# A change to a kernel

A Trainium2 kernel in raw Bass. Each change is traced through the code before it is run; then its result is given, and at the end why.

## The inputs

From the reference program:

~~~python
kernel_name = 'mk_early_fusion_d1_tok_img256_r4_fdeaf4'
~~~

The reference program's inputs, by name, type and shape:

~~~text
x: float32 [8, 64, 128, 64]
txt: float32 [8, 32, 64]
L0_tok_W: float32 [64, 1152]
L0_attn_w_qkv: float32 [192, 64]
L0_attn_w_proj: float32 [64, 64]
L0_attn_b_proj: float32 [64]
L0_ffn_gate_w: float32 [64, 8]
L0_ffn_gate_b: float32 [8]
L0_ffn_W1: float32 [8, 64, 128]
L0_ffn_b1: float32 [8, 128]
L0_ffn_W2: float32 [8, 128, 64]
L0_ffn_b2: float32 [8, 64]
~~~

## The kernel

This version passes the check below. Parts that the changes do not touch are left out, as marked.

~~~python
from contextlib import ExitStack
import concourse.bass as bass
from concourse import mybir
F32 = mybir.dt.float32
BF16 = mybir.dt.bfloat16
I32 = mybir.dt.int32
ALU = mybir.AluOpType
ACT = mybir.ActivationFunctionType
AX = mybir.AxisListType
P = 128
B, C, T, V = 8, 64, 128, 64
TXT = 32
D = 64
PATCH, STRIDE = 16, 8
NPATCH = T // STRIDE
NFREQ = PATCH // 2 + 1
IMG = V * NPATCH
L = IMG + TXT
H, DH = 4, 16
E, HID = 8, 128
PAIRS = B // 2
CH = L // 3
NCH = 3
QTP = IMG // P + 1
LP = QTP * P
KT = IMG // P
HALF = IMG // 2
SCALE = float(DH) ** -0.5
EPS = 1e-5
ROWS = 6 * DH
UNITS = NCH * (1 + KT * H)
GROUPS = NCH * KT
QT = H * KT
MAXU = 2 * QT + 2 + NCH
PARTS = [(0, 0), (0, 1), (1, 0), (0, 2), (1, 1), (2, 0)]
C_ID, C_CENTRE, C_MEAN, C_DEN, C_FOLD, C_DFT, C_ORDER, C_TAIL = 0, 128, 256, 384, 512, 576, 592, 600
C_COLS = 632
AT_VALUES = [0, 3]
AT_RECIP = 5
AT_FINISH = [15, 18, 21, 24, 27, 30]
AT_EMBED = [list(range(32, 47, 2)), list(range(48, 63, 2))]
AT_TOKENISE = [AT_EMBED[0][-1], AT_EMBED[1][-1], 65, 67, 69, 71, 74, 77, 79, 81]
FIRST_MAX = 14
AT_SHIFT = FIRST_MAX + 71
AT_PROJECT = {"odd": [34, 37, 40], "even": [88, 91, 94]}
EARLY_PROJECT = [4, 7, 10]
EARLY_VALUES = [13, 16]
EARLY_EMBED = [list(range(20, 35, 2)), list(range(36, 51, 2))]
EARLY_TOKENISE = [EARLY_EMBED[0][-1], EARLY_EMBED[1][-1], 51, 52, 54, 56, 58, 61, 63, 65]
PV_LAG = 2 * H
N_SETUP = 11
SHIFT_DMAS = 3
N_FFN = 8
PRESETS = 21
USES = {"tokenise": 10, "project": 3, "values": 2, "shift": 1, "finish": 6}
def build(nc, x, txt, tok_w, w_qkv, w_proj, b_proj, gate_w, gate_b, w1, b1, w2, b2, consts, out):
    with ExitStack() as ctx:
        def sb(name, shape, dt=F32):
            return ctx.enter_context(nc.sbuf_tensor(name, shape, dt))
        def bank(name):
            return ctx.enter_context(nc.psum_tensor(name, [P, 512], F32))
        def sem(name):
            return ctx.enter_context(nc.semaphore(name))
        cw_dram = nc.dram_tensor("gates_by_expert", [E, B * L], F32, kind="Internal").ap()
# ... lines 65 to 75 left out
        projT = sb("projT", [P, D])
        proj_bias = sb("proj_bias", [P, 1])
        gate_sb = sb("gate_sb", [P, E])
        gate_bias = sb("gate_bias", [P, E])
        w1_sb = sb("w1_sb", [P, E, HID])
        w01, w10, w20 = [sb(name, [P, E, HID], BF16) for name in ("w01", "w10", "w20")]
        w2_sb = sb("w2_sb", [P, E, D])
        biases = sb("biases", [P, E + E // 2])
        b1_sb, b2_sb = biases[:, 0:E], biases[:, E:E + E // 2]
        bias_in = sb("bias_in", [E + E // 2, P])
        tok_m = sb("tok_m", [P, 8, D])
        h2_all = sb("h2_all", [P, PAIRS, L])
        xc = sb("xc", [P, L])
        sq = sb("sq", [P, L])
        xn = sb("xn", [P, L])
        roots = sb("roots", [P, 2 * KT + 2])
        root_work = sb("root_work", [P, 2, 2 * KT + 2])
        qk_part = x_part = [sb(f"part{i}", [P, L], BF16) for i in range(3)]
        x_rest = sq
        TILES = 2 * KT + 2
        gate_pair = sb("gate_pair", [P, 2, E])
        logits = sb("logits", [P, TILES, E])
        gate_e = sb("gate_e", [P, TILES, E])
        rest = sb("rest", [P, TILES, E])
        hit = sb("hit", [P, TILES, E])
# ... lines 101 to 104 left out
        cw_tail = sb("cw_tail", [2 * E, TXT])
        banks = [bank(f"bank{i}") for i in range(8)]
        score_bank = banks[0:3]
        o_bank = banks[3]
        max_bank = banks[4:7]
        side_bank = banks[7]
        setup_loaded = sem("setup_loaded")
        ffn_loaded = sem("ffn_loaded")
# ... lines 113 to 121 left out
        h_stored = sem("h_stored")
# ... lines 123 to 134 left out
        exp_done = sem("exp_done")
        pv_done = sem("pv_done")
        o_ready = sem("o_ready")
        o_free = sem("o_free")
        den_moved = sem("den_moved")
        recip_done = sem("recip_done")
        recip_moved = sem("recip_moved")
        on_ready = sem("on_ready")
        norm_full = sem("norm_full")
        norm_read = sem("norm_read")
        x_part0 = sem("x_part0")
        x_split = sem("x_split")
        x_stacked = sem("x_stacked")
        gate_step = sem("gate_step")
        gate_exp = sem("gate_exp")
        cw_stored = sem("cw_stored")
        cw_loaded = [sem("cw_loaded0"), sem("cw_loaded1")]
        h2_loaded = [sem("h2_loaded0"), sem("h2_loaded1")]
        hid_full = sem("hid_full")
        gelu_done = sem("gelu_done")
        y_full = sem("y_full")
        y_read = sem("y_read")
        summed = sem("summed")
        out_full = sem("out_full")
        out_read = sem("out_read")
        out_stored = sem("out_stored")
        zeroed = sem("zeroed")
        phase1 = ExitStack()
        def sb1(name, shape, dt=F32):
            return phase1.enter_context(nc.sbuf_tensor(name, shape, dt))
        xt = [sb1(f"x{i}", [P, NPATCH + 1, 4, V]) for i in range(2)]
        text_in = sb1("text_in", [TXT, 2, D])
        h_new = sb1("h_new", [P, L])
        h_res = sb1("h_res", [P, L])
        qk_rest = sb1("qk_rest", [P, L])
        qs = [sb1(f"q_stack{i}", [P, H, LP], BF16) for i in range(2)]
        ks = [sb1(f"k_stack{i}", [P, H, LP], BF16) for i in range(2)]
        v_tiles = [sb1(f"v_tiles{i}", [P, KT, H, 32]) for i in range(2)]
        v_tail = [sb1(f"v_tail{i}", [P, P]) for i in range(2)]
        max_parts = sb1("max_parts", [P, QT, 3])
        max_tail = sb1("max_tail", [P, NCH])
        negm = sb1("negm", [P, 2, P])
        m_part = sb1("m_part", [H * QTP, 3, P], BF16)
        m_rest = sb1("m_rest", [H * QTP, P])
        probs = sb1("probs", [P, 3, H, CH])
        tok_in = probs[0:2 * NFREQ, :, :, :].rearrange("r i h l -> r (i h l)")[:, 0:D * C]\
            .rearrange("r (d c) -> r d c", c=C)
        probs_tail = [sb1(f"probs_tail{i}", [P, CH]) for i in range(NCH)]
        ot = [sb1(f"heads_out{i}", [P, L]) for i in range(2)]
        den = sb1("den", [P, H * L // P])
        recip_rows = sb1("recip_rows", [P, L])
        recip = sb1("recip", [P, L])
        on = sb1("on", [P, L])
        g_values0 = USES["tokenise"] + USES["project"]
        g_project1 = g_values0 + USES["values"]
        g_values1 = g_project1 + USES["project"]
        g_tokenise1 = g_values1 + USES["values"]
        g_shift0 = g_tokenise1 + USES["tokenise"]
        g_slot0 = g_shift0 + 1
        per_slot = USES["values"] + USES["finish"] + USES["shift"] + USES["project"]
        g_slot1 = g_slot0 + USES["shift"] + USES["project"]
        per_round = 2 * per_slot + USES["tokenise"]
        def slot_plan(odd, q):
            return (2 * q + 1, g_slot1 + per_round * q) if odd else (2 * q + 2, g_slot1 + per_slot + per_round * q)
        def side_steps(u, stages, b, par, q, g):
            ahead = q + 1 if par else q + 2
            order = []
            if u == 0:
                for i in range(2):
                    if "maxima" in stages:
                        order.append(("stack", i, b + 1, 1 - par, q + 1, g))
                    if "finish" in stages:
                        order.append(("spread", i, b - 1, 1 - par, q, g))
            if u == AT_RECIP and "finish" in stages:
                order.append(("recip", 0, b - 1, 1 - par, q, g))
            if u == 0 and "load" in stages:
                order.append(("load", 0, None, None, q + 2, g))
            for stage, at, t, tpar, pair in (("values", AT_VALUES, b + 1, 1 - par, q + 1),
                                             ("finish", AT_FINISH, b - 1, 1 - par, q),
                                             ("tokenise", AT_TOKENISE, None, None, q + 2),
                                             ("project", AT_PROJECT["odd"] if par else [], b + 2, par, ahead),
                                             ("shift", [AT_SHIFT], b + 1, 1 - par, q + 1),
                                             ("project", [] if par else AT_PROJECT["even"], b + 2, par, ahead)):
                if stage in stages:
                    if u in at:
                        order.append((stage, at.index(u), t, tpar, pair, g))
                    if stage == "tokenise":
                        for i in range(2):
                            if u in AT_EMBED[i][:-1]:
                                order.append(("embed", (i, AT_EMBED[i].index(u)), None, None, pair, g))
                    if at:
                        g = g + USES[stage]
            if "maxima" in stages and FIRST_MAX <= u < FIRST_MAX + MAXU:
                order.append(("maxima", u - FIRST_MAX, b + 1, 1 - par, q + 1, g))
            return order
        FIRST_NORM = {10: [("centre", 0)], 12: [("centre", 1)], 14: [("centre", 2)], 18: [("roots", 0)],
# ... lines 231 to 234 left out
        NEXT = ("values", "maxima", "shift")
        BESIDE = {0: ("maxima", "shift", "project"), "odd": NEXT + ("load", "project", "finish"),
                  "even": NEXT + ("project", "finish", "tokenise"), 5: NEXT + ("project", "finish"),
                  6: NEXT + ("finish",), 7: ("finish",)}
        def run_phase1(eng, attend_unit, side, after_slot, norm_step=None):
            def slot(b, par, q, g, stages):
                for u in range(UNITS):
                    attend_unit(b, par, u, g)
                    for step in side_steps(u, stages, b, par, q, g):
                        side(*step)
                    if isinstance(b, int) and b == B - 1 and norm_step:
                        for name, i in FIRST_NORM.get(u, []):
                            norm_step(eng, name, i, 0)
                after_slot(b, par)
            for i in range(USES["tokenise"]):
                for j in range(7 if i < 2 else 0):
                    side("embed", (i, j), None, None, 0, 0)
                side("tokenise", i, None, None, 0, 0)
            for i in range(USES["project"]):
                side("project", i, 0, 0, 0, USES["tokenise"])
            for i in range(2):
                side("stack", i, 0, 0, 0, 0)
            for i in range(USES["values"]):
                side("values", i, 0, 0, 0, g_values0)
            for u in range(MAXU):
                side("maxima", u, 0, 0, 0, g_project1)
                if u in EARLY_PROJECT:
                    side("project", EARLY_PROJECT.index(u), 1, 1, 0, g_project1)
                if u in EARLY_VALUES:
                    side("values", EARLY_VALUES.index(u), 1, 1, 0, g_values1)
                for i, at in enumerate(EARLY_TOKENISE):
                    if i < 2 and u in EARLY_EMBED[i][:-1]:
                        side("embed", (i, EARLY_EMBED[i].index(u)), None, None, 1, g_tokenise1)
                    if u == at:
                        side("tokenise", i, None, None, 1, g_tokenise1)
            side("shift", 0, 0, 0, 0, g_shift0)
            slot(0, 0, -1, g_slot0, BESIDE[0])
            with eng.Fori(0, 2) as q:
                b, g = slot_plan(True, q)
                slot(b, 1, q, g, BESIDE["odd"])
                b, g = slot_plan(False, q)
                slot(b, 0, q, g, BESIDE["even"])
            b, g = slot_plan(True, 2)
            slot(b, 1, 2, g, BESIDE[5])
            slot(6, 0, 2, g + per_slot, BESIDE[6])
            g7 = g + 2 * per_slot - USES["project"]
            slot(7, 1, 3, g7, BESIDE[7])
            for stage, i in (("spread", 0), ("recip", 0), ("spread", 1)):
                side(stage, i, 7, 1, 3, g7)
            for i in range(USES["finish"]):
                side("finish", i, 7, 1, 3, g7 + USES["finish"])
        def at_least(eng, s, value):
            if not isinstance(value, int) or value > 0:
                eng.wait_ge(s, value)
        def in_prologue(g):
            return isinstance(g, int) and g < g_values0
        def step_bank(i, g):
            return banks[(g + i) % 8] if in_prologue(g) else side_bank
        def all_free(i, g):
            return in_prologue(g) and g + i in (1, 2, 4, 5, 8, 9, 11, 12)
        def full(eng, i, g):
            eng.wait_ge(side_full, g + i + 1)
            return step_bank(i, g)
        def freed(eng, i, g):
            at_least(eng, side_free, g + i + 1)
        X_DMAS = 9
        ROOT_STEPS = 12
        chunk = [slice(c * CH, (c + 1) * CH) for c in range(NCH)]
        NORM_TILES = [slice(P * t, min(P * t + P, L)) for t in range(KT + 1)]
        WIDE = 3 * P
        wide = [slice(WIDE * i, min(WIDE * i + WIDE, L)) for i in range(NCH)]
        def token_variances(bank, squares):
            for t, tokens in enumerate(NORM_TILES):
                rows = slice(0, tokens.stop - tokens.start)
                last = nc.tensor.matmul(bank[rows, 2 * t:2 * t + 2], squares[:, tokens], mean[:, 0:P:D],
                                        start=True, stop=True)
            return last
        def inverse_roots(dve, y, work, bank, done, n):
            v, t = work[:, 0, :], work[:, 1, :]
            base = ROOT_STEPS * n
            full, tail = slice(0, 2 * KT), slice(2 * KT, 2 * KT + 2)
            nc.vector.tensor_scalar(v[:, full], bank[:, full], EPS, None, ALU.add).then_inc(done, 1)
            nc.vector.tensor_scalar(v[0:TXT, tail], bank[0:TXT, tail], EPS, None, ALU.add).then_inc(done, 1)
# ... lines 318 to 322 left out
            for newton in range(3):
# ... lines 324 to 331 left out
                    last.then_inc(done, 1)
                step += 3
            return last
        def spread_roots(bank, roots, i):
            for t in range(3 * i, 3 * i + 3):
                tokens = NORM_TILES[t]
                n = tokens.stop - tokens.start
                for bp in range(2):
                    last = nc.tensor.matmul(bank[D * bp:D * bp + D, tokens.start - WIDE * i:tokens.stop - WIDE * i],
                                            roots[0:n, 2 * t + bp:2 * t + bp + 1].broadcast_to([n, D]),
                                            ident[0:n, 0:n], start=True, stop=True)
            return last
        X_STACKS = 8
        KPB = NCH * E
        YPB = KPB // 2
        NORM_FILLS = 2 * NCH + 3
        ROOTS, GATES, TURN = NCH, 2 * NCH + 1, 2 * NCH + 2
        CHOICE = 17
        order = cst[:, C_ORDER:C_ORDER + E]
        def norm_bank(p, fill):
            return banks[4 + fill % 3] if isinstance(p, int) and p == 0 else banks[7]
        def over_slots(ap):
            return ap.unsqueeze(1).broadcast_to([P, TILES, E])
        def over_experts(ap):
            return ap.broadcast_to([P, TILES, E])
        def norm_scalar(act, name, i, p):
            if name == "centre":
                if i == 0:
                    at_least(act, x_split, 3 * p)
                act.wait_ge(norm_full, NORM_FILLS * p + i + 1)
                src = norm_bank(p, i)[:, 0:CH]
                nc.scalar.activation(xc[:, chunk[i]], src, ACT.Copy)
                nc.scalar.activation(sq[:, chunk[i]], src, ACT.Square).then_inc(norm_read, 1)
            elif name == "gates":
                act.wait_ge(norm_read, NORM_FILLS * p + GATES)
                at_least(act, x_stacked, 16 * X_STACKS * p)
                nc.scalar.activation(x_part[0][:, :], xn[:, :], ACT.Copy).then_inc(x_part0, 1)
            elif (name, i) == ("choose", 1):
                act.wait_ge(gate_step, CHOICE * p + 2)
                nc.scalar.activation(gate_e[:, :, :], gate_e[:, :, :], ACT.Exp).then_inc(gate_exp, 1)
        v = nc.vector
        lg = logits[:, :, :]
        CHOOSE = [
            lambda: v.tensor_reduce(top[:, :, :], lg, AX.X, ALU.max),
            lambda: v.tensor_tensor(gate_e[:, :, :], lg, over_experts(top[:, :, :]), ALU.subtract),
            lambda: v.tensor_tensor(hit[:, :, :], lg, over_experts(top[:, :, :]), ALU.is_equal),
            lambda: v.tensor_tensor(hit[:, :, :], hit[:, :, :], over_slots(order), ALU.mult),
            lambda: v.tensor_reduce(top[:, :, :], hit[:, :, :], AX.X, ALU.max),
# ... lines 380 to 393 left out
        def norm_vector(dve, name, i, p):
            if name == "centre" and isinstance(p, int) and p == 0:
                if i == 0:
# ... lines 397 to 400 left out
                    for bp in range(2):
                        rows = slice(D * bp, D * bp + D)
                        v.tensor_copy(gate_pair[rows, bp, :], gate_sb[rows, :]).then_inc(zeroed, 1)
            elif name == "roots":
                dve.wait_ge(norm_full, NORM_FILLS * p + ROOTS + 1)
# ... lines 406 to 432 left out
            elif name == "split":
# ... lines 434 to 436 left out
                elif i == 1:
                    dve.wait_ge(x_split, 3 * p + 1)
                    ins = v.tensor_copy(x_part[1][:, :], x_rest[:, :])
                else:
                    dve.wait_ge(x_split, 3 * p + 2)
                    ins = v.tensor_tensor(x_part[2][:, :], x_rest[:, :], x_part[1][:, :], ALU.subtract)
                ins.then_inc(x_split, 1)
            elif name == "turn":
                dve.wait_ge(norm_full, NORM_FILLS * p + TURN + 1)
                at_least(dve, cw_stored, 16 * 3 * p)
                bank = norm_bank(p, TURN)
                v.tensor_copy(cw_t[:, :], bank[:, 0:P])
                v.tensor_copy(cw_tail[:, :], bank[0:2 * E, P:P + TXT]).then_inc(norm_read, 1)
        def norm_tensor(pe, name, i, p):
            fill = {"centre": i, "roots": ROOTS, "scale": ROOTS + 1 + i, "gates": GATES, "turn": TURN}.get(name)
            if fill is None:
                return
            bank = norm_bank(p, fill)
            if not (isinstance(p, int) and p == 0 and name in ("centre", "scale") and i > 0):
                at_least(pe, norm_read, NORM_FILLS * p + fill)
            if name == "centre":
                if i == 0:
                    if isinstance(p, int) and p == 0:
                        pe.wait_ge(h_stored, 16)
                    at_least(pe, out_read, 2 * p - 3)
                last = nc.tensor.matmul(bank[:, 0:CH], centre,
                                        h2_all[:, bass.ds(p, 1), chunk[i]].rearrange("p o l -> p (o l)"),
                                        start=True, stop=True)
            elif name == "roots":
                last = token_variances(bank, sq)
            elif name == "scale":
                last = spread_roots(bank, roots, i)
            elif name == "gates":
                pe.wait_ge(zeroed, 4)
                at_least(pe, out_read, 2 * p - 2)
                for t in range(KT):
                    nc.tensor.matmul(bank[:, 2 * E * t:2 * E * t + 2 * E], xn[:, P * t:P * t + P],
                                     gate_pair[:, :, :].rearrange("p b e -> p (b e)"), start=True, stop=True)
                last = nc.tensor.matmul(bank[0:TXT, P:P + 2 * E], xn[:, IMG:L],
                                        gate_pair[:, :, :].rearrange("p b e -> p (b e)"), start=True, stop=True)
            else:
                pe.wait_ge(gate_step, CHOICE * (p + 1))
                nc.tensor.transpose(bank[:, 0:P], hit[:, 0:2 * KT, :].rearrange("p t e -> p (t e)"), ident)
# ... lines 480 to 483 left out
        def store_gates(sp, p):
            sp.wait_ge(norm_read, NORM_FILLS * (p + 1))
            for bp in range(2):
                first = L * (2 * p + bp)
                sp.dma_start(cw_dram[:, first:first + IMG].rearrange("e (t j) -> t e j", t=KT),
                             cw_t[D * bp:D * bp + D, :]).then_inc(cw_stored, 16)
            sp.dma_start(cw_dram.rearrange("e (b l) -> b e l", b=B)[2 * p:2 * p + 2, :, IMG:L], cw_tail[:, :])\
              .then_inc(cw_stored, 16)
            sp.wait_ge(cw_stored, 16 * 3 * (p + 1))
        with nc.Block() as block:
            @block.sync
            def _(sp):
                def load_x(pair):
                    for bp in range(2):
                        src = x[bass.ds(2 * pair + bp, 1)].rearrange("o c t v -> (o c) t v")
                        for th in range(2):
                            part = slice(C * th, C * th + C)
                            sp.dma_start(xt[bp][part, 0:NPATCH, :, :],
                                         src.rearrange("c (j h t) v -> h c j t v", h=2, t=4)[th])\
                              .then_inc(x_loaded, 16)
                            sp.dma_start(xt[bp][part, NPATCH, :, :],
                                         src[:, T - 1:T, :].broadcast_to([C, 4, V])).then_inc(x_loaded, 16)
                    sp.dma_start(text_in[:, :, :], txt[bass.ds(2 * pair, 2)].rearrange("b t d -> t b d"))\
                      .then_inc(x_loaded, 16)
# ... lines 508 to 514 left out
                for half in range(2):
                    sp.dma_start(v_in[:, half, :], w_qkv[2 * D:3 * D, :]).then_inc(setup_loaded, 16)
                sp.dma_start(bias_in[0:E, :], b1).then_inc(setup_loaded, 16)
                sp.dma_start(bias_in[E:E + E // 2, :], b2.rearrange("(k o) n -> k (o n)", o=2))\
# ... lines 519 to 522 left out
                for half in range(2):
                    rows = slice(D * half, D * half + D)
                    sp.dma_start(proj_bias[rows, :], b_proj.rearrange("(n o) -> n o", o=1)).then_inc(ffn_loaded, 16)
                    sp.dma_start(gate_sb[rows, :], gate_w).then_inc(ffn_loaded, 16)
                    sp.dma_start(w1_sb[rows, :, :], w1.rearrange("e c n -> c e n")).then_inc(ffn_loaded, 16)
                sp.dma_start(gate_bias[:, :], gate_b.rearrange("(o e) -> o e", o=1).broadcast_to([P, E]))\
                  .then_inc(ffn_loaded, 16)
                sp.dma_start(w2_sb[:, :, :], w2.rearrange("e n c -> n e c")).then_inc(ffn_loaded, 16)
                def stack_parts(par, products):
                    for n in products:
                        a, k = PARTS[n]
                        rows = slice(DH * n, DH * n + DH)
                        sp.dma_start(qs[par][rows, :, 0:L], qk_part[a][0:D, :]).then_inc(stacked, 16)
                        sp.dma_start(ks[par][rows, :, 0:L], qk_part[k][D:P, :]).then_inc(stacked, 16)
                def attend_unit(b, par, u, g):
                    pass
                def side(stage, i, t, par, pair, g):
                    if (stage, i) == ("spread", 0):
                        sp.wait_ge(o_free, NCH * (t + 1))
                        sp.dma_start(den[:, :], ot[par][DH:P:32, :]).then_inc(den_moved, 16)
                    elif stage == "spread":
                        sp.wait_ge(recip_done, t + 1)
                        sp.dma_start(recip_rows[DH:P:32, :], den[:, :]).then_inc(recip_moved, 16)
                    elif (stage, i) == ("stack", 0):
                        attended, split = UNITS * (t - 1), NCH * (t + 1)
                        at_least(sp, scores_ready, attended)
                        sp.wait_ge(part1_done, split)
                        sp.wait_ge(part2_done, split)
                        sp.wait_ge(part3_done, split)
                        stack_parts(par, range(3))
                    elif stage == "stack":
                        stack_parts(par, range(3, 6))
                    elif stage == "shift":
                        sp.wait_ge(shift_step, 3 * (t + 1))
                        for n in range(3):
                            row = slice(ROWS + n, ROWS + n + 1)
                            sp.dma_start(qs[par][row, :, :], m_part[:, n, :]).then_inc(shifted, 16)
                    elif stage == "load":
                        sp.wait_ge(side_free, g)
                        load_x(pair)
                    elif stage == "tokenise" and isinstance(pair, int) and pair == 0 and i == 2:
                        sp.wait_ge(side_full, 3)
                        load_x(1)
                    elif stage == "tokenise" and isinstance(pair, int) and pair == 0 and i == 3:
                        freed(sp, 2, g)
                        sp.dma_start(h_res[:, :], h_new[:, :]).then_inc(h_copied, 16)
                    elif stage == "finish" and i == 5 and par == 1:
                        freed(sp, 5, g)
                        sp.dma_start(h2_all[:, bass.ds(pair, 1), :].rearrange("p o l -> p (o l)"), h_res[:, :])\
                          .then_inc(h_stored, 16)
                        sp.wait_ge(h_stored, 16 * (pair + 1))
                        if not (isinstance(t, int) and t == B - 1):
                            sp.dma_start(h_res[:, :], h_new[:, :]).then_inc(h_copied, 16)
                run_phase1(nc.sync, attend_unit, side, lambda b, par: None,
                           lambda eng, name, i, p: store_gates(sp, p) if name == "turn" else None)
                sp.wait_ge(ffn_loaded, 16 * N_FFN)
            @block.gpsimd
            def _(pool):
                def side(stage, i, t, par, pair, g):
                    if stage == "project":
                        pool.wait_ge(part2_done, NCH * t + i + 1)
                        at_least(pool, stacked, 16 * 12 * t)
                        nc.gpsimd.tensor_tensor(qk_part[2][:, chunk[i]], qk_rest[:, chunk[i]], qk_part[1][:, chunk[i]],
                                                ALU.subtract).then_inc(part3_done, 1)
                    elif stage == "finish" and i % 2 == 0:
                        freed(pool, i, g)
                        c = i // 2
                        nc.gpsimd.tensor_tensor(on[:, chunk[c]], ot[par][:, chunk[c]], recip[:, chunk[c]], ALU.mult)\
                          .then_inc(on_ready, 1)
                run_phase1(nc.gpsimd, lambda b, par, u, g: None, side, lambda b, par: None)
            @block.scalar
            def _(act):
                act.wait_ge(setup_psum, 1)
                nc.scalar.activation(qkT[:, :], banks[0][:, 0:P], ACT.Copy)
                act.wait_ge(preset, 2)
                for i in range(2):
                    rows = slice(D * i, D * i + D)
                    nc.scalar.activation(vT[rows, i, :], banks[0][rows, P:P + D], ACT.Copy)
                nc.scalar.activation(biases[:, :], banks[0][:, 2 * P:2 * P + E + E // 2], ACT.Copy)
                nc.scalar.activation(projT[:, :], banks[0][:, P + D:P + 2 * D], ACT.Copy).then_inc(setup_done, 1)
                def evacuate_o(b, par, qc):
                    act.wait_ge(o_ready, NCH * b + qc + 1)
                    nc.scalar.activation(ot[par][:, chunk[qc]], o_bank[:, 0:CH], ACT.Copy).then_inc(o_free, 1)
                def attend_unit(b, par, u, g):
                    qc, r = divmod(u, 1 + KT * H)
                    act.wait_ge(scores_ready, UNITS * b + u + 1)
                    src = score_bank[u % 3][:, 0:CH]
                    if r == 0:
                        nc.scalar.activation(probs_tail[qc][:, :], src, ACT.Exp, scale=SCALE).then_inc(exp_done, 1)
                        return
                    kt, h = divmod(r - 1, H)
                    group = KT * qc + kt
                    if h == 0:
                        at_least(act, pv_done, GROUPS * b + group - 2)
                    nc.scalar.activation(probs[:, group % 3, h, :], src, ACT.Exp, scale=SCALE).then_inc(exp_done, 1)
                    if r == 6 and qc > 0:
                        evacuate_o(b, par, qc - 1)
                def side(stage, i, t, par, pair, g):
                    if stage == "project":
                        bank = full(act, i, g)
                        at_least(act, stacked, 16 * 12 * t)
                        nc.scalar.activation(qk_part[0][:, chunk[i]], bank[:, 0:CH], ACT.Copy).then_inc(part1_done, 1)
                    elif stage == "values":
                        bank = full(act, i, g)
                        if i == 0:
                            nc.scalar.activation(v_tiles[par][:, :, :, 0:DH].rearrange("p k h d -> p (k h) d"),
                                                 bank[:, :].rearrange("p (k d) -> p k d", d=DH), ACT.Copy)\
                              .then_inc(side_free, 1)
                        else:
                            for h in range(H):
                                rows = slice(32 * h, 32 * h + 32)
                                last = nc.scalar.activation(v_tail[par][rows, 32 * h:32 * h + DH], bank[rows, 0:DH], ACT.Copy)
                            last.then_inc(side_free, 1)
                    elif stage == "tokenise" and i in (0, 2):
                        bank = full(act, i, g)
                        at_least(act, h_copied, 16 * pair)
                        cols, n = (slice(0, HALF), HALF) if i == 0 else (slice(IMG, L), TXT)
                        nc.scalar.activation(h_new[:, cols], bank[:, 0:n], ACT.Copy).then_inc(side_free, 1)
                    elif stage == "tokenise" and 3 <= i < 6:
                        c = i - 3
                        bank = full(act, i, g)
                        nc.scalar.activation(xc[:, chunk[c]], bank[:, 0:CH], ACT.Copy)
                        nc.scalar.activation(sq[:, chunk[c]], bank[:, 0:CH], ACT.Square).then_inc(side_free, 1)
                    elif stage == "finish" and i % 2 == 0:
                        bank = full(act, i, g)
                        nc.scalar.activation(recip[:, chunk[i // 2]], bank[:, 0:CH], ACT.Copy).then_inc(side_free, 1)
                run_phase1(nc.scalar, attend_unit, side, lambda b, par: evacuate_o(b, par, NCH - 1), norm_scalar)
            @block.vector
            def _(dve):
# ... lines 652 to 667 left out
                nc.vector.tensor_copy(tok_m[:, :, :].rearrange("p k d -> p d k"),
                                      banks[1][:, :].rearrange("p (d k) -> p d k", k=8)).then_inc(setup_done, 1)
                def side(stage, i, t, par, pair, g):
                    if stage == "recip":
                        dve.wait_ge(den_moved, 16 * (t + 1))
# ... lines 673 to 724 left out
                    elif stage == "tokenise" and i == 6:
                        inverse_roots(dve, roots[:, :], root_work, full(dve, i, g), roots_step, pair).then_inc(side_free, 1)
                    elif stage == "tokenise" and i > 6:
                        bank, tokens = full(dve, i, g), wide[i - 7]
                        nc.vector.tensor_tensor(xn[:, tokens], xc[:, tokens], bank[:, 0:tokens.stop - tokens.start],
                                                ALU.mult).then_inc(side_free, 1)
                    elif stage == "finish":
                        c = i // 2
                        if i % 2 == 1:
                            bank = full(dve, i, g)
                            rows = slice(D * par, D * par + D)
                            dve.wait_ge(h_copied, 16 * (pair + 1))
                            dve.wait_ge(ffn_loaded, 16 * N_FFN)
                            nc.vector.scalar_tensor_tensor(out=h_res[rows, chunk[c]], in0=bank[rows, 0:CH],
# ... lines 739 to 760 left out
            def _(pe):
# ... lines 762 to 791 left out
                def attend_unit(b, par, u, g):
# ... lines 793 to 807 left out
                    if chunk_of >= 0 and step % H == 0 and step < H * KT:
                        heads_times_v(b, par, KT * chunk_of + step // H, g)
                def embed(bank, half, part):
                    next_block, t4 = divmod(part, 4)
                    first = NPATCH // 2 * half + next_block
                    for bp in range(2):
                        last = nc.tensor.matmul(bank[D * bp:D * bp + D, :], tok_m[:, part, :],
                                                xt[bp][:, first:first + NPATCH // 2, t4, :],
                                                start=(part == 0), stop=(part == 7), skip_group_check=True)
                    return last
                def side(stage, i, t, par, pair, g):
                    rows = None if par is None else slice(D * par, D * par + D)
                    if stage == "maxima":
# ... lines 821 to 842 left out
                    if stage == "embed":
                        half, part = i
                        if part == 0:
                            if half == 0:
                                pe.wait_ge(x_loaded, 16 * X_DMAS * (pair + 1))
                            if not all_free(half, g):
                                freed(pe, half - 1, g)
# ... lines 850 to 898 left out
        x01 = sb("x01", [P, B, L], BF16)
        x02 = sb("x02", [P, B, L], BF16)
# ... lines 901 to 907 left out
        AT_NORM = {0: [("centre", 0)], 1: [("centre", 1)], 2: [("centre", 2)],
# ... lines 909 to 912 left out
        FOLD_LAST, FOLD_FIRST = 8, 20
        def run_phase2(eng, product, norm_step, fold_batch, step_first=False):
            def pair(n):
                ends = isinstance(n, int) and n == PAIRS - 1
                for m in range(2 * YPB):
                    bp, place = divmod(m, YPB)
                    c, k = divmod(place, 4)
                    if not step_first:
                        product(2 * n + bp, bp, c, k, n)
                    for name, i in [] if ends else AT_NORM.get(m, []):
                        norm_step(eng, name, i, n + 1)
                    if step_first:
                        product(2 * n + bp, bp, c, k, n)
                    if m == FOLD_LAST and not (isinstance(n, int) and n == 0):
                        fold_batch(2 * n - 1, 1, NORM_FILLS * (n + 1) + (0 if ends else GATES))
                    if m == FOLD_FIRST:
                        fold_batch(2 * n, 0, NORM_FILLS * (n + 1) + (0 if ends else NORM_FILLS))
            pair(0)
            with eng.Fori(1, PAIRS - 1) as n:
                pair(n)
            pair(PAIRS - 1)
        with nc.Block() as block:
            @block.sync
            def _(sp):
                def stack(p):
                    sp.wait_ge(x_split, 3 * p + 3)
                    for bp in range(2):
                        rows = slice(D * bp, D * bp + D)
                        for half, to, part in ((0, x01, 0), (1, x01, 1), (0, x02, 0), (1, x02, 2)):
                            sp.dma_start(to[D * half:D * half + D, 2 * p + bp, :], x_part[part][rows, :])\
                              .then_inc(x_stacked, 16)
                def load_gates(b):
                    at_least(sp, y_read, YPB * (b - 1))
                    for o in range(2):
                        src = cw_dram.rearrange("(k o) (b l) -> o b k l", o=2, b=B)[o, b]
                        sp.dma_start(cwb[b % 2][D * o:D * o + D, :, :],
                                     src.unsqueeze(0).broadcast_to([D, E // 2, L])).then_inc(cw_loaded[b % 2], 16)
                def load_h2(b):
                    rows = slice(D * (b % 2), D * (b % 2) + D)
                    sp.dma_start(h2[b % 2][:, :], h2_all[rows, b // 2, :]).then_inc(h2_loaded[b % 2], 16)
                def store(b):
                    sp.wait_ge(out_read, b + 1)
                    rows = out[b, 0:IMG, :].rearrange("(v t o) c -> o v t c", t=KT, o=2)
                    for o in range(2):
                        sp.dma_start(rows[o], outs[b % 2][V * o:V * o + V, :, :]).then_inc(out_stored, 16)
                    sp.dma_start(out[b, IMG:L, :], out_tail[b % 2][:, :]).then_inc(out_stored, 16)
                    sp.wait_ge(out_stored, 16 * 3 * (b + 1))
                    if b + 2 < B:
                        load_h2(b + 2)
                for b in range(2):
                    load_h2(b)
                stack(0)
                load_gates(0)
                for n in range(PAIRS):
                    load_gates(2 * n + 1)
                    if n > 0:
                        store(2 * n - 1)
                    if n + 1 < PAIRS:
                        stack(n + 1)
                        store_gates(sp, n + 1)
                        load_gates(2 * n + 2)
                    store(2 * n)
                store(B - 1)
            @block.gpsimd
            def _(pool):
                def product(b, bp, c, k, n):
                    if k == 0:
                        return
                    dst = acc[:, bp, chunk[c]]
                    first = YPB * b + 4 * c
                    if (c, k) == (0, 1):
                        at_least(pool, out_full, b - 1)
                    at_least(pool, summed, first + k - 1)
                    pool.wait_ge(y_read, first + k + 1)
                    nc.gpsimd.tensor_tensor(dst, prod[:, 0, :] if k == 1 else dst, prod[:, k, :], ALU.add)\
                      .then_inc(summed, 1)
                    if k == 3:
                        if c == 0:
                            pool.wait_ge(h2_loaded[bp], 16 * (n + 1))
                        pool.wait_ge(summed, first + 3)
                        nc.gpsimd.tensor_tensor(acc[0:D, bp, chunk[c]], acc[0:D, bp, chunk[c]], h2[bp][:, chunk[c]],
                                                ALU.add).then_inc(summed, 1)
                run_phase2(nc.gpsimd, product, lambda eng, name, i, p: None, lambda b, bp, fills: None, step_first=True)
            @block.scalar
            def _(act):
                def product(b, bp, c, k, n):
                    for e in (2 * k, 2 * k + 1):
                        act.wait_ge(hid_full, KPB * b + E * c + e + 1)
                        at_least(act, y_full, YPB * b + (E * c + e) // 2 - 1)
                        nc.scalar.activation(hid[:, e % 4, :], banks[e % 4][:, 0:CH], ACT.Gelu,
                                             bias=b1_sb[:, e:e + 1]).then_inc(gelu_done, 1)
                def evacuate_out(b, bp, fills):
                    act.wait_ge(out_full, b + 1)
                    nc.scalar.activation(outs[bp][:, :, :].rearrange("p t c -> p (t c)"), banks[6][:, :], ACT.Copy)
                    nc.scalar.activation(out_tail[bp][:, :], banks[7][0:TXT, 0:D], ACT.Copy).then_inc(out_read, 1)
                run_phase2(nc.scalar, product, norm_scalar, evacuate_out)
                evacuate_out(B - 1, 1, 0)
            @block.vector
            def _(dve):
                def product(b, bp, c, k, n):
                    if (c, k) == (0, 0):
                        dve.wait_ge(cw_loaded[bp], 16 * 2 * (n + 1))
                    dve.wait_ge(y_full, YPB * b + 4 * c + k + 1)
                    at_least(dve, summed, YPB * b + 4 * (c - 1) + max(k, 1))
                    nc.vector.scalar_tensor_tensor(out=prod[:, k, :], in0=banks[4 + k % 2][:, 0:CH], scalar=b2_sb[:, k:k + 1],
                                           in1=cwb[bp][:, k, chunk[c]], op0=ALU.add, op1=ALU.mult).then_inc(y_read, 1)
                run_phase2(nc.vector, product, norm_vector, lambda b, bp, fills: None, step_first=True)
            @block.tensor
            def _(pe):
                def experts_out(b, bp, c, k):
                    pe.wait_ge(gelu_done, KPB * b + E * c + 2 * k + 2)
                    at_least(pe, y_read, YPB * b + 4 * c + k - 1)
                    for o in range(2):
                        e = 2 * k + o
                        last = nc.tensor.matmul(banks[4 + k % 2][D * o:D * o + D, 0:CH], w2_sb[:, e, :],
                                                hid[:, e % 4, :], start=True, stop=True)
                    last.then_inc(y_full, 1)
                def product(b, bp, c, k, n):
                    if (bp, c, k) == (0, 0, 0):
                        pe.wait_ge(x_stacked, 16 * X_STACKS * (n + 1))
                        if isinstance(n, int) and n == 0:
                            pe.wait_ge(w_split, 7)
                    for e in (2 * k, 2 * k + 1):
                        at_least(pe, gelu_done, KPB * b + E * c + e - 3)
                        for i, (w, xs) in enumerate(((w01, x01), (w10, x01), (w20, x02))):
                            last = nc.tensor.matmul(banks[e % 4][:, 0:CH], w[:, e, :],
                                                    xs[:, bass.ds(b, 1), chunk[c]].rearrange("p o l -> p (o l)"),
                                                    start=(i == 0), stop=(i == 2))
                        last.then_inc(hid_full, 1)
                    if k > 0:
                        experts_out(b, bp, c, k - 1)
                    elif c > 0:
                        experts_out(b, bp, c - 1, 3)
                    elif bp > 0 or not (isinstance(n, int) and n == 0):
                        experts_out(b - 1, 1 - bp, NCH - 1, 3)
                def fold_batch(b, bp, fills):
                    pe.wait_ge(norm_read, fills)
                    at_least(pe, out_read, b)
                    pe.wait_ge(summed, YPB * (b + 1))
                    for t in range(KT):
                        nc.tensor.matmul(banks[6][:, D * t:D * t + D], acc[:, bp, P * t:P * t + P], fold,
                                         start=True, stop=True)
                    nc.tensor.matmul(banks[7][0:TXT, 0:D], acc[:, bp, IMG:L], fold, start=True, stop=True)\
                      .then_inc(out_full, 1)
                run_phase2(nc.tensor, product, norm_tensor, fold_batch)
                experts_out(B - 1, 1, NCH - 1, 3)
                fold_batch(B - 1, 1, NORM_FILLS * PAIRS)
# ... lines 1060 to 1076 left out
_INS = ["x", "txt", "L0_tok_W", "L0_attn_w_qkv", "L0_attn_w_proj", "L0_attn_b_proj", "L0_ffn_gate_w",
        "L0_ffn_gate_b", "L0_ffn_W1", "L0_ffn_b1", "L0_ffn_W2", "L0_ffn_b2"]
def kernel(**inputs):
    import numpy as np
    import concourse.bacc as bacc
    from concourse.bass_utils import run_bass_kernel_spmd
    nc = bacc.Bacc("TRN2", target_bir_lowering=False, num_devices=1)
    arrays = {f"in_{name}": np.ascontiguousarray(inputs[name]) for name in _INS}
    arrays["in_constants"] = constants()
    args = [nc.dram_tensor(n, a.shape, mybir.dt.from_np(a.dtype), kind="ExternalInput").ap() for n, a in arrays.items()]
    out = nc.dram_tensor("out_0", (B, L, D), F32, kind="ExternalOutput").ap()
    build(nc, *args, out)
    return run_bass_kernel_spmd(nc, [arrays], core_ids=[0]).results[0]["out_0"]
~~~

## The check

Each version is built for the chip and then run in the instruction-level simulator with its race detector on. The run must end, and the outputs must be finite and agree with the reference within bounds. A version can fail by a data race, a semaphore race, a deadlock, NaN or inf, wrong values, a read of memory that it has not written, or a refusal by the build. The simulator fills memory that was never written with NaN and refuses most reads of bytes that still belong to an earlier tile.

## Change 1, to the kernel above

~~~diff
--- before.py
+++ after.py
@@ -85,6 +85,7 @@
         bias_in = sb("bias_in", [E + E // 2, P])
         tok_m = sb("tok_m", [P, 8, D])
         h2_all = sb("h2_all", [P, PAIRS, L])
+        h_res = sb("h_res", [P, L])
         xc = sb("xc", [P, L])
         sq = sb("sq", [P, L])
         xn = sb("xn", [P, L])
@@ -165,7 +166,6 @@
         xt = [sb1(f"x{i}", [P, NPATCH + 1, 4, V]) for i in range(2)]
         text_in = sb1("text_in", [TXT, 2, D])
         h_new = sb1("h_new", [P, L])
-        h_res = sb1("h_res", [P, L])
         qk_rest = sb1("qk_rest", [P, L])
         qs = [sb1(f"q_stack{i}", [P, H, LP], BF16) for i in range(2)]
         ks = [sb1(f"k_stack{i}", [P, H, LP], BF16) for i in range(2)]
@@ -194,6 +194,7 @@
         per_slot = USES["values"] + USES["finish"] + USES["shift"] + USES["project"]
         g_slot1 = g_slot0 + USES["shift"] + USES["project"]
         per_round = 2 * per_slot + USES["tokenise"]
+        g_epilogue = g_slot1 + 2 * per_round + 2 * per_slot - USES["project"] + USES["finish"]
         def slot_plan(odd, q):
             return (2 * q + 1, g_slot1 + per_round * q) if odd else (2 * q + 2, g_slot1 + per_slot + per_round * q)
         def side_steps(u, stages, b, par, q, g):
@@ -282,16 +283,19 @@
             for stage, i in (("spread", 0), ("recip", 0), ("spread", 1)):
                 side(stage, i, 7, 1, 3, g7)
             for i in range(USES["finish"]):
-                side("finish", i, 7, 1, 3, g7 + USES["finish"])
+                side("finish", i, 7, 1, 3, g_epilogue)
+            assert g_epilogue == g7 + USES["finish"]
         def at_least(eng, s, value):
             if not isinstance(value, int) or value > 0:
                 eng.wait_ge(s, value)
         def in_prologue(g):
             return isinstance(g, int) and g < g_values0
+        def in_epilogue(g):
+            return isinstance(g, int) and g == g_epilogue
         def step_bank(i, g):
-            return banks[(g + i) % 8] if in_prologue(g) else side_bank
+            return banks[(g + i) % 8] if in_prologue(g) else banks[i] if in_epilogue(g) else side_bank
         def all_free(i, g):
-            return in_prologue(g) and g + i in (1, 2, 4, 5, 8, 9, 11, 12)
+            return in_prologue(g) and g + i in (1, 2, 4, 5, 8, 9, 11, 12) or in_epilogue(g) and i in (2, 4)
         def full(eng, i, g):
             eng.wait_ge(side_full, g + i + 1)
             return step_bank(i, g)
@@ -341,7 +345,7 @@
                                             roots[0:n, 2 * t + bp:2 * t + bp + 1].broadcast_to([n, D]),
                                             ident[0:n, 0:n], start=True, stop=True)
             return last
-        X_STACKS = 8
+        X_STACKS = 4
         KPB = NCH * E
         YPB = KPB // 2
         NORM_FILLS = 2 * NCH + 3
@@ -364,7 +368,7 @@
                 nc.scalar.activation(sq[:, chunk[i]], src, ACT.Square).then_inc(norm_read, 1)
             elif name == "gates":
                 act.wait_ge(norm_read, NORM_FILLS * p + GATES)
-                at_least(act, x_stacked, 16 * X_STACKS * p)
+                at_least(act, x_stacked, 16 * X_STACKS * 2 * p)
                 nc.scalar.activation(x_part[0][:, :], xn[:, :], ACT.Copy).then_inc(x_part0, 1)
             elif (name, i) == ("choose", 1):
                 act.wait_ge(gate_step, CHOICE * p + 2)
@@ -456,8 +460,7 @@
                 at_least(pe, norm_read, NORM_FILLS * p + fill)
             if name == "centre":
                 if i == 0:
-                    if isinstance(p, int) and p == 0:
-                        pe.wait_ge(h_stored, 16)
+                    pe.wait_ge(h_stored, 16 * (p + 1))
                     at_least(pe, out_read, 2 * p - 3)
                 last = nc.tensor.matmul(bank[:, 0:CH], centre,
                                         h2_all[:, bass.ds(p, 1), chunk[i]].rearrange("p o l -> p (o l)"),
@@ -570,8 +573,8 @@
                         freed(sp, 5, g)
                         sp.dma_start(h2_all[:, bass.ds(pair, 1), :].rearrange("p o l -> p (o l)"), h_res[:, :])\
                           .then_inc(h_stored, 16)
-                        sp.wait_ge(h_stored, 16 * (pair + 1))
                         if not (isinstance(t, int) and t == B - 1):
+                            sp.wait_ge(h_stored, 16 * (pair + 1))
                             sp.dma_start(h_res[:, :], h_new[:, :]).then_inc(h_copied, 16)
                 run_phase1(nc.sync, attend_unit, side, lambda b, par: None,
                            lambda eng, name, i, p: store_gates(sp, p) if name == "turn" else None)
@@ -934,13 +937,11 @@
         with nc.Block() as block:
             @block.sync
             def _(sp):
-                def stack(p):
-                    sp.wait_ge(x_split, 3 * p + 3)
-                    for bp in range(2):
-                        rows = slice(D * bp, D * bp + D)
-                        for half, to, part in ((0, x01, 0), (1, x01, 1), (0, x02, 0), (1, x02, 2)):
-                            sp.dma_start(to[D * half:D * half + D, 2 * p + bp, :], x_part[part][rows, :])\
-                              .then_inc(x_stacked, 16)
+                def stack(b):
+                    sp.wait_ge(x_split, 3 * (b // 2) + 3)
+                    rows = slice(D * (b % 2), D * (b % 2) + D)
+                    for half, to, part in ((0, x01, 0), (1, x01, 1), (0, x02, 0), (1, x02, 2)):
+                        sp.dma_start(to[D * half:D * half + D, b, :], x_part[part][rows, :]).then_inc(x_stacked, 16)
                 def load_gates(b):
                     at_least(sp, y_read, YPB * (b - 1))
                     for o in range(2):
@@ -959,16 +960,18 @@
                     sp.wait_ge(out_stored, 16 * 3 * (b + 1))
                     if b + 2 < B:
                         load_h2(b + 2)
+                stack(0)
+                load_gates(0)
+                stack(1)
                 for b in range(2):
                     load_h2(b)
-                stack(0)
-                load_gates(0)
                 for n in range(PAIRS):
                     load_gates(2 * n + 1)
                     if n > 0:
                         store(2 * n - 1)
                     if n + 1 < PAIRS:
-                        stack(n + 1)
+                        stack(2 * n + 2)
+                        stack(2 * n + 3)
                         store_gates(sp, n + 1)
                         load_gates(2 * n + 2)
                     store(2 * n)
@@ -1028,9 +1031,9 @@
                                                 hid[:, e % 4, :], start=True, stop=True)
                     last.then_inc(y_full, 1)
                 def product(b, bp, c, k, n):
-                    if (bp, c, k) == (0, 0, 0):
-                        pe.wait_ge(x_stacked, 16 * X_STACKS * (n + 1))
-                        if isinstance(n, int) and n == 0:
+                    if (c, k) == (0, 0):
+                        pe.wait_ge(x_stacked, 16 * X_STACKS * (b + 1))
+                        if isinstance(b, int) and b == 0:
                             pe.wait_ge(w_split, 7)
                     for e in (2 * k, 2 * k + 1):
                         at_least(pe, gelu_done, KPB * b + E * c + e - 3)
~~~

### Trace

1. The hunks in order.
- `h_res` moves from `sb1` to `sb`: [128, 1056] F32, 4224 bytes per partition, now live in both phases.
- `g_epilogue` is added, and the last six finish steps receive it.
- `in_epilogue`, `step_bank` and `all_free` put those steps on banks 0..5; steps 2 and 4 skip the `side_free` wait.
- `X_STACKS` goes from 8 to 4; the ACT `gates` wait gains a factor 2.
- `centre` waits on `h_stored` for every pair.
- The last SP wait on `h_stored` is dropped.
- `stack` is per batch: four DMAs into `x01`/`x02`, semaphore `x_stacked`.
- The SP prologue order becomes stack(0), load_gates(0), stack(1), load_h2; the loop stacks 2n+2 and 2n+3.
- PE `product` waits on `x_stacked` at every batch.

2. Space and life of `h_res`. Phase 1 holds the same tensors as before. Phase 2 gains 4224 bytes, but its visible tensors (`x01`, `x02` at 16896 each, and gates, acc, prod, hid, outs) are near 100 KB. The visible phase 1 tensors are near 130 KB (`xt` 34816, `qs`/`ks` 36864, `probs` 16896, and more). The peak should stay in phase 1. The last DMA out of `h_res` may run into phase 2, and its source is no longer reused there.

3. Does `g_epilogue` equal its assert? `per_slot` = 2+6+1+3 = 12 and `per_round` = 34. With g = `g_slot1` + 68, g7 = g + 21 and the last base is g + 27. `g_epilogue` = `g_slot1` + 68 + 24 - 3 + 6 = g + 27. Equal. Slot 7 uses base g + 21, and slot 6 ends at g + 21, so no other step is given this base.

4. Is bank 0, 1 or 2 still being read by an exp? UNITS = 99, so units 96, 97, 98 use banks 0, 1, 2. `("spread", 0)` on SP waits `o_free` for 24, which ACT raises in `evacuate_o(7, ...)`, behind those exps on its FIFO queue. Then come `den_moved`, the DVE reciprocal, `recip_done` and `recip_moved`. The PE finish body is left out, but it must consume `recip_rows`, which arrives through this chain. Bank 3 is read by that same `evacuate_o`. The chain covers both.

5. Banks 4 and 5 carry norm fills of pair 0: fill % 3 gives bank 4 for fills 0, 3, 6, and bank 5 for 1, 4, 7. The PE waits `norm_read` >= 7 before gates (fill 7), which closes bank 4, and >= 8 before turn (fill 8), which closes bank 5. Most FIRST_NORM entries are left out. Turn is placed inside slot 7 if `store_gates` is to run there, so nothing printed opposes the banks.

6. Can skipping waits at steps 2 and 4 confuse `side_free`? Step 1 is freed by DVE and step 2 by ACT, so their increments may swap. The waits that follow are `freed(2)`, value g+3, from PE step 3 and Pool. Step 3 is not yet filled, so g+3 needs steps 0, 1 and 2 all freed. Likewise `freed(4)` at g+5 needs steps 3 and 4, and SP `freed(5)` needs all six. The ambiguous values g+2 and g+4 have no printed waiter in the epilogue. Each step has its own bank. The question closes.

7. `h_stored`. Pairs 0 to 2 keep the wait before `h_res` is rewritten; only t == 7 drops it. Increments are one DMA at a time, so values 16, 32, 48, 64 are each unambiguous. PE centre for p = 3 waits 64. SP `load_h2(6)` also reads pair 3 and has no such wait. It follows `store(4)`, which waits `out_read` >= 5. That needs `fold_batch(4)` at m = 20 of n = 2, after centre 0 at m = 0, where PE waited for 64. The transitive order holds.

8. `x_part` reuse. ACT waits 16*4*2*p = 128p. For p = 1 that is all eight DMAs of stack(0) and stack(1), the same value as before. This closes the write after read.

9. PE and `x_stacked` in the first trip. SP runs `stack(0)`: one wait, `x_split` >= 3, then four DMAs of 16 each. `load_gates(0)` calls `at_least(sp, y_read, 12 * -1)`, which emits no wait. `stack(1)` repeats `x_split` >= 3, already met, and issues four more. Eight DMAs can therefore be in flight on one semaphore, 128 in total.
PE at b = 0 does `pe.wait_ge(x_stacked, 16 * X_STACKS * (b + 1))`, that is 64. Must the 64 come from stack(0)? The DMAs sit on one SP queue. The Trainium skill's DMA page states that completion is not FIFO per issuing engine, and that two DMAs in flight sharing a semaphore can let the earlier threshold pass on the later one's engine completions. So increments of stack(1), writing `x01[:, 1, :]`, can make up 64 while a stack(0) DMA has not landed in `x01[:, 0, :]`. The two gate loads between them count on `cw_loaded[0]` and hold nothing back. The former wait was 128 with exactly eight DMAs issued, which needed all of them.

10. Does a later wait rescue it? The next statement in `product` waits `w_split`, concerning weights. The matmul then reads `xs[:, bass.ds(b, 1), chunk[c]]`. Nothing else depends on these DMAs. In the middle, n = 1 on SP issues `stack(4)` and `stack(5)` with only `x_split` >= 9, and PE at b = 4 waits 320 while the count may run from 256 to 384: the same ambiguity. For n = 2, `stack(6)` and `stack(7)` give 448 against 384 to 512. Odd batches wait for the full 128-multiple and are sound. Even batches 0, 2, 4, 6 are all exposed.

11. Slot counts and deadlock. `x_stacked` totals 8*64 = 512, and the b = 7 wait is 512. SP issues stack(2n+3) before `store_gates(n+1)`, and its `x_split` threshold is that of stack(2n+2). No cycle appears.

12. Weighing. The epilogue banks, `h_stored` and space close, subject to the unseen lines. What remains is the `x_stacked` wait at half the in-flight count, which increments of either batch can meet. It is present in the code on every schedule, starting with batch 0, and a race detector should report it as a semaphore race. The unordered read of `x01` is its consequence, so a data race label ranks second. The forecast is a failure by semaphore race.

Verdict before the run: it fails with a semaphore race (chance of passing: 9 in 100).

### Result

The version failed with a semaphore race.

~~~text
SemaphoreRace: PE (I-10483) waits for semaphore $136 x_stacked >= 64, which can be met by SP (I-8880) (incremented it to 16), SP (I-8881) (incremented it to 32), SP (I-8882) (incremented it to 48), SP (I-8883) (incremented it to 64) and also by SP (I-8882) (incremented it to 48), SP (I-8883) (incremented it to 64), SP (I-8887) (incremented it to 80), SP (I-8888) (incremented it to 96): on hardware the wait may pass after either.
~~~

## Trying a fix

Step 9 found this fault. PE's `x_stacked >= 64` may be met by I-8880 to I-8883 of `stack(0)`, or by I-8882, I-8883 and `stack(1)`'s I-8887, I-8888. A semaphore per batch parity separates the groups; the ACT guard must then wait on both.

~~~diff
--- before.py
+++ after.py
@@ -146,5 +146,5 @@
         x_part0 = sem("x_part0")
         x_split = sem("x_split")
-        x_stacked = sem("x_stacked")
+        x_stacked = [sem("x_stacked0"), sem("x_stacked1")]
         gate_step = sem("gate_step")
         gate_exp = sem("gate_exp")
@@ -369,5 +369,6 @@
             elif name == "gates":
                 act.wait_ge(norm_read, NORM_FILLS * p + GATES)
-                at_least(act, x_stacked, 16 * X_STACKS * 2 * p)
+                for bp in range(2):
+                    at_least(act, x_stacked[bp], 16 * X_STACKS * p)
                 nc.scalar.activation(x_part[0][:, :], xn[:, :], ACT.Copy).then_inc(x_part0, 1)
             elif (name, i) == ("choose", 1):
@@ -942,5 +943,6 @@
                     rows = slice(D * (b % 2), D * (b % 2) + D)
                     for half, to, part in ((0, x01, 0), (1, x01, 1), (0, x02, 0), (1, x02, 2)):
-                        sp.dma_start(to[D * half:D * half + D, b, :], x_part[part][rows, :]).then_inc(x_stacked, 16)
+                        sp.dma_start(to[D * half:D * half + D, b, :], x_part[part][rows, :])\
+                          .then_inc(x_stacked[b % 2], 16)
                 def load_gates(b):
                     at_least(sp, y_read, YPB * (b - 1))
@@ -1033,5 +1035,5 @@
                 def product(b, bp, c, k, n):
                     if (c, k) == (0, 0):
-                        pe.wait_ge(x_stacked, 16 * X_STACKS * (b + 1))
+                        pe.wait_ge(x_stacked[bp], 16 * X_STACKS * (n + 1))
                         if isinstance(b, int) and b == 0:
                             pe.wait_ge(w_split, 7)
~~~

Each semaphore gains exactly 64 per pair. The next pair's increments follow `x_split`, and so the ACT wait on both full counts; PE's threshold then has only one set of increments. Both `bp` values keep `stack(b)` behind one `x_split` wait. The risks are one more semaphore, a use of `x_stacked` in a left-out line, and a second fault in the epilogue banks or `h_stored` that the first one hid. These seem small. Chance of passing: 88 in 100.

The patched version passed the check.

The passing run confirms the cause and clears the check, `h_stored` and epilogue hunks included, though none was tested alone; the patched version was not run on a chip. The patch cures the fault: it keeps a wait per batch, adds no unneeded order and costs one semaphore. The forecast's "The next pair's increments follow `x_split`, and so the ACT wait" rests partly on left-out split lines.

## Why change 1 failed

The deciding rule is in the Trainium skill's DMA page: completion is not FIFO per issuing engine, and a shared semaphore can pass a threshold on a later DMA's increments. A chip could therefore let PE read stale `x01` or `x02`. Before the change the first wait asked for 128 with exactly eight DMAs issued, so nothing but the full landing of both batches could meet it.

The trace in hindsight. Step 9 decided it. Step 10 is false where it says "Nothing else depends on these DMAs": ACT's `gates` step waits on `x_stacked`, as step 8 itself uses. That does not protect PE's first read. Step 2 rests on rough totals, step 5 on a guessed place for turn, and steps 4 and 6 on left-out PE finish lines. The patched version passes with those parts unchanged, so the check finds no fault in them; that proves none of them alone, nor for a chip. No second fault showed.

To carry over. When one batch of DMAs on a semaphore is split into two smaller waits, check whether the second group can be issued before the first threshold is met; if so, the first wait does not identify its own group.
